# A change to a kernel

A Trainium2 kernel in Tile for eight cores. Each change is traced through the code before it is run; then its result is given, and at the end why.

## The inputs

From the reference program:

~~~python
kernel_name = 'mk_adj_resnorm_d2_adj_512_b29884'
def setup_float32(seed: int = 0):
    np.random.seed(seed)
    _w = jnp.asarray
    def _rec_inputs():
        import jax
        import jax.numpy as jnp
        _gk = jax.random.key(0)
        x = -0.0005207 + 1.001 * jax.random.normal(jax.random.fold_in(_gk, 1), (4096, 512), jnp.float32)
        _a = jax.random.bernoulli(jax.random.fold_in(_gk, 2), 0.0078125, (4096, 4096))
        _af = _a.astype(jnp.float32)
        adj = _af
        return x, adj
    x, adj = _rec_inputs()
    def _L0_gnn_setup():
        import jax, jax.numpy as jnp
        import numpy as np
        N = 4096
        IN = 512
        D = 128
        H = 4
        SLOPE = 0.2
        NEG = -1e+30
        key = jax.random.key(0)
        ks = jax.random.split(key, 8)
        stdv = 1.0 / np.sqrt(H * D)
        inputs = jax.random.normal(ks[0], (N, IN), jnp.float32)
        adjacency = jax.random.randint(ks[1], (N, N), 0, 2).astype(jnp.float32)
        weight = jax.random.uniform(ks[2], (IN, H * D), jnp.float32, -stdv, stdv)
        weight_u = jax.random.uniform(ks[3], (H, D, 1), jnp.float32, -1.0, 1.0)
        weight_v = jax.random.uniform(ks[4], (H, D, 1), jnp.float32, -1.0, 1.0)
        bias = jax.random.uniform(ks[5], (1, H * D), jnp.float32, -stdv, stdv)
        proj_w = jax.random.normal(ks[6], (IN, H * D), jnp.float32) * 0.02
        proj_b = jnp.zeros((H * D,), jnp.float32)
        return {'inputs': inputs, 'adjacency': adjacency, 'weight': weight, 'weight_u': weight_u, 'weight_v': weight_v, 'bias': bias, 'proj_w': proj_w, 'proj_b': proj_b}
    _L0_gnn_all = _L0_gnn_setup()
    _L0_gnn_in = {k: v for k, v in _L0_gnn_all.items() if k in ('weight', 'weight_u', 'weight_v', 'bias', 'proj_w', 'proj_b', )}
    del _L0_gnn_all
    def _L1_gnn_setup():
        import jax, jax.numpy as jnp
        import numpy as np
        N = 4096
        INPUT_DIM = 512
        KEY_DIM = 64
        OUT_DIM = 512
        N_HEADS = 8
        IDENTITY_BIAS = 0.01
        MASK_VAL = 1e+16
        def _xavier(key, shape, gain=np.sqrt(2.0)):
            std = gain * np.sqrt(2.0 / (shape[-2] + shape[-1]))
            return jax.random.normal(key, shape, dtype=jnp.float32) * np.float32(std)
        key = jax.random.key(0)
        kx, ka, kk, kq, kv, ko = jax.random.split(key, 6)
        node_matrix = jax.random.normal(kx, (N, INPUT_DIM), dtype=jnp.float32)
        adjacency_matrix = jax.random.bernoulli(ka, 0.01, (N, N)).astype(jnp.float32)
        Wks = _xavier(kk, (N_HEADS, INPUT_DIM, KEY_DIM))
        Wqs = _xavier(kq, (N_HEADS, INPUT_DIM, KEY_DIM))
        Wvs = _xavier(kv, (N_HEADS, INPUT_DIM, KEY_DIM))
        Wo = _xavier(ko, (N_HEADS, KEY_DIM, OUT_DIM))
        return {'node_matrix': node_matrix, 'adjacency_matrix': adjacency_matrix, 'Wks': Wks, 'Wqs': Wqs, 'Wvs': Wvs, 'Wo': Wo}
    _L1_gnn_all = _L1_gnn_setup()
    _L1_gnn_in = {k: v for k, v in _L1_gnn_all.items() if k in ('Wks', 'Wqs', 'Wvs', 'Wo', )}
    del _L1_gnn_all
    return {
        "x": x,
        "adj": adj,
        "L0_gnn_weight": _L0_gnn_in["weight"],
        "L0_gnn_weight_u": _L0_gnn_in["weight_u"],
        "L0_gnn_weight_v": _L0_gnn_in["weight_v"],
        "L0_gnn_bias": _L0_gnn_in["bias"],
        "L0_gnn_proj_w": _L0_gnn_in["proj_w"],
        "L0_gnn_proj_b": _L0_gnn_in["proj_b"],
        "L1_gnn_Wks": _L1_gnn_in["Wks"],
        "L1_gnn_Wqs": _L1_gnn_in["Wqs"],
        "L1_gnn_Wvs": _L1_gnn_in["Wvs"],
        "L1_gnn_Wo": _L1_gnn_in["Wo"],
    }
def setup_inputs():
    return {k: jnp.asarray(v).astype(jnp.bfloat16) for k, v in setup_float32(0).items()}
~~~

## The kernel

This version passes the check below. Lines that stand in the diff are not repeated here, as marked.

~~~python
import concourse.bass as bass
import concourse.tile as tile
from concourse import mybir
from concourse.bass import MemoryType
from concourse.masks import make_identity
AF = mybir.ActivationFunctionType
ALU = mybir.AluOpType
BF = mybir.dt.bfloat16
F32 = mybir.dt.float32
GROUPS = [list(range(8))]
ALL = ("core_a", "core_b", "hbm")
def input_shard_spec():
    return {"x": (ALL, None), "adj": (ALL, None)}
def kernel(tc, ins, outs):
    nc = tc.nc
# ... lines 16 to 274 stand in the diff
~~~

## The check

Each version is built for the chip and then run in the instruction-level simulator with its race detector on. The run must end, and the outputs must be finite and agree with the reference within bounds. A version can fail by a data race, a semaphore race, a deadlock, NaN or inf, wrong values, a read of memory that it has not written, or a refusal by the build. The simulator fills memory that was never written with NaN and refuses most reads of bytes that still belong to an earlier tile. Tile gives a tile its slot at its first write; tiles of one tag take their slots in the order in which the code first writes them, while other ready work may be reordered; a deadlock over slots is found when the kernel is built. The race detector takes semaphore waits and drains, with what follows from them, as order. Queue order serves between TensorE's matmuls and transposes, except in the row-tile case below; on another engine it does not order a compute instruction's write after an earlier compute instruction's read, whatever the distance. It also counts as data races, when nothing orders them, two engines on one PSUM bank and 32-partition quadrant, reads included; two matmuls from different row tiles of one tiling mode into one bank and quadrant; and two Pool instructions in which different Q7 cores both read or both write the same 16 partitions, the cores being counted from each operand's start partition. A wait on an engine's compute instruction covers its earlier compute instructions. Most reads of SBUF or PSUM bytes last written under another tensor's name are refused, padding included.

## Change 1, to the kernel above

~~~diff
--- before.py
+++ after.py
@@ -16,259 +16,448 @@
     out = outs[0]
     pid = nc.vector.partition_id()
     nc.scalar.preload_act_table_set("natural_log_exp_and_others")
+    V, S, G, PE = nc.vector, nc.scalar, nc.gpsimd, nc.tensor
     def bcast(dst, src, cc, sem):
         n = cc.remote_dma_broadcast_einops(dst, src, remote_sem=sem, repeat="R p f -> S p R f")
         cc.wait_inc(sem, n, acquire=[dst])
-    with tc.tile_pool(name="keep", bufs=1) as keep, tc.tile_pool(name="small", bufs=4) as small:
+    with (
+        tc.tile_pool(name="keep", bufs=1) as keep,
+        tc.tile_pool(name="small", bufs=4) as small,
+        tc.tile_pool(name="stage", bufs=4) as stage,
+        tc.tile_pool(name="pw", bufs=4) as pw,
+        tc.tile_pool(name="xb", bufs=2) as xb,
+        tc.tile_pool(name="pss", bufs=3, space=MemoryType.PSUM) as pss,
+        tc.tile_pool(name="pso", bufs=1, space=MemoryType.PSUM) as pso,
+    ):
+        def sp(dt, shape):
+            return pss.tile(shape, dt, name="s", tag="s")
         ident = keep.tile([128, 128], BF, name="ident")
         make_identity(nc, ident[:])
-        eyec = keep.tile([128, 128], BF, name="eyec")
-        nc.vector.tensor_scalar(eyec[:], ident[:], 1.010050167084168, None, ALU.mult)
-        adjT = keep.tile([128, 8, 4, 512], BF, name="adjT")
-        x1 = keep.tile([128, 4, 512], F32, name="x1")
+        xwt = keep.tile([128, 4160], BF, name="xw", tag="A")
+        xw = xwt[:, 0:4096].rearrange("p (t c f) -> p t c f", t=2, c=4)
+        x_sb, w_sb = xw[:, 0], xw[:, 1]
+        uvn = keep.tile([8, 128], BF, name="uvn")
+        bias = keep.tile([128, 512], BF, name="bias", tag="sa0")
+        pbias = keep.tile([128, 512], BF, name="pbias", tag="sa1")
+        pj = keep.tile([128, 4, 512], BF, name="pj", tag="C")
         wq = keep.tile([128, 4, 512], BF, name="wq")
         wk = keep.tile([128, 4, 512], BF, name="wk")
         wv = keep.tile([128, 4, 512], BF, name="wv")
         wo = keep.tile([128, 4, 512], BF, name="wo")
+        S.dma_start(out=w_sb, in_=ins["L0_gnn_weight"].rearrange("(c p) f -> p c f", p=128))
+        nc.sync.dma_start(out=x_sb, in_=ins["x"].rearrange("(c p) f -> p c f", p=128))
+        S.dma_start(out=uvn[0:4, :], in_=ins["L0_gnn_weight_u"].rearrange("h d o -> h (d o)"))
+        S.dma_start(out=uvn[4:8, :], in_=ins["L0_gnn_weight_v"].rearrange("h d o -> h (d o)"))
+        adjt = [stage.tile([128, 2, 4, 512], BF, name="adjn", tag="stage") for q in range(4)]
+        adjn = [adjt[r // 2][:, r % 2] for r in range(8)]
+        def load_adj(r):
+            nc.sync.dma_start(out=adjn[r], in_=ins["adj"][:, r * 512 : (r + 1) * 512].rearrange("(c p) f -> p c f", p=128))
+        load_adj(0)
+        load_adj(1)
+        nc.sync.dma_start(out=pj[:], in_=ins["L0_gnn_proj_w"].rearrange("(c p) f -> p c f", p=128))
+        S.dma_start(out=bias[:], in_=ins["L0_gnn_bias"].partition_broadcast(128) if False else ins["L0_gnn_bias"][:, :].to_broadcast([128, 512]))
+        S.dma_start(out=pbias[:], in_=ins["L0_gnn_proj_b"][:].unsqueeze(0).to_broadcast([128, 512]))
+        load_adj(2)
+        load_adj(3)
+        adjT = keep.tile([128, 8, 4, 512], BF, name="adjT")
+        x1 = keep.tile([128, 4, 512], F32, name="x1")
         qbd = keep.tile([128, 4, 4, 2, 128], BF, name="qbd")
         kown = keep.tile([128, 4, 4, 128], BF, name="kown")
         vown = keep.tile([128, 4, 8, 65], BF, name="vown")
-        ktall = [keep.tile([128, 8, 512], BF, name="ktall%d" % b) for b in range(4)]
-        nc.gpsimd.memset(qbd[:], 0.0)
-        nc.gpsimd.memset(vown[:, :, :, 64:65], 1.0)
+        eyec = keep.tile([128, 128], BF, name="eyec")
         epsc = keep.tile([128, 1], F32, name="epsc")
-        nc.vector.memset(epsc[:], 1e-5)
-        def layernorm(dst, src, dst2=None):
-            st = small.tile([128, 6], F32, name="st")
-            nc.vector.bn_stats(st[:], src)
-            mv = small.tile([128, 2], F32, name="mv")
-            nc.vector.bn_aggr(mv[:], st[:])
-            lnv = small.tile([128, 1], F32, name="lnv")
-            nc.scalar.activation(lnv[:], mv[:, 1:2], AF.Ln, bias=epsc[:, 0:1])
-            rstd = small.tile([128, 1], F32, name="rstd")
-            nc.scalar.activation(rstd[:], lnv[:], AF.Exp, scale=-0.5)
-            nc.vector.tensor_scalar(dst, src, mv[:, 0:1], rstd[:, 0:1], ALU.subtract, ALU.mult)
-        with (
-            tc.tile_pool(name="l0", bufs=1) as l0,
-            tc.tile_pool(name="adjs", bufs=3) as adjs,
-            tc.tile_pool(name="pw", bufs=4) as pw,
-            tc.tile_pool(name="psw", bufs=4, space=MemoryType.PSUM) as psw,
-            tc.tile_pool(name="psa", bufs=2, space=MemoryType.PSUM) as psa,
-        ):
-            x_sb = l0.tile([128, 4, 512], BF, name="x_sb")
-            w_sb = l0.tile([128, 4, 512], BF, name="w_sb")
-            pj = l0.tile([128, 4, 512], BF, name="pj")
-            uvn = l0.tile([8, 128], BF, name="uvn")
-            brow = l0.tile([2, 512], BF, name="brow")
-            nc.sync.dma_start(out=x_sb[:], in_=ins["x"].rearrange("(c p) f -> p c f", p=128))
-            nc.scalar.dma_start(out=w_sb[:], in_=ins["L0_gnn_weight"].rearrange("(c p) f -> p c f", p=128))
-            nc.scalar.dma_start(out=uvn[0:4, :], in_=ins["L0_gnn_weight_u"].rearrange("h d o -> h (d o)"))
-            nc.scalar.dma_start(out=uvn[4:8, :], in_=ins["L0_gnn_weight_v"].rearrange("h d o -> h (d o)"))
-            adjn = []
-            for r in range(8):
-                a = adjs.tile([128, 4, 512], BF, name="adjn")
-                nc.sync.dma_start(out=a[:], in_=ins["adj"][:, r * 512 : (r + 1) * 512].rearrange("(c p) f -> p c f", p=128))
-                adjn.append(a)
-                if r == 1:
-                    nc.sync.dma_start(out=pj[:], in_=ins["L0_gnn_proj_w"].rearrange("(c p) f -> p c f", p=128))
-                    nc.sync.dma_start(out=brow[0:1, :], in_=ins["L0_gnn_bias"][:, :])
-                    nc.sync.dma_start(out=brow[1:2, :], in_=ins["L0_gnn_proj_b"][:].unsqueeze(0))
-            for t, n in ((wk, "L1_gnn_Wks"), (wq, "L1_gnn_Wqs"), (wv, "L1_gnn_Wvs")):
-                for h in range(8):
-                    nc.sync.dma_start(out=t[:, :, h * 64 : (h + 1) * 64], in_=ins[n][h].rearrange("(c p) k -> p c k", p=128))
-            nc.sync.dma_start(out=wo[:], in_=ins["L1_gnn_Wo"].rearrange("(a e) k o -> (e k) a o", e=2))
-            def transpose4(dst, src_of, n=4):
-                ps = psw.tile([128, n, 128], BF, name="w")
-                for c in range(n):
-                    nc.tensor.transpose(ps[:, c, :], src_of(c), ident[:])
-                return ps
-            ones2 = l0.tile([2, 128], BF, name="ones2")
-            nc.vector.memset(ones2[:], 1.0)
-            xT = l0.tile([128, 4, 512], BF, name="xT")
+        zr = keep.tile([1, 512], BF, name="zr")
+        G.memset(qbd[:], 0.0)
+        G.memset(vown[:, :, :, 64:65], 1.0)
+        V.memset(epsc[:], 1e-5)
+        V.memset(zr[:], 0.0)
+        V.tensor_scalar(eyec[:], ident[:], 1.010050167084168, None, ALU.mult)
+        G.tensor_tensor(x1[:, 3, :], bias[:], pbias[:], ALU.add)
+        for b in range(3):
+            G.tensor_tensor(x1[:, b, :], x_sb[:, b, :], x1[:, 3, :], ALU.add)
+        G.tensor_tensor(x1[:, 3, :], x_sb[:, 3, :], x1[:, 3, :], ALU.add)
+        xwT = keep.tile([128, 2, 4, 512], BF, name="xwT", tag="B")
+        xT, wT = xwT[:, 0], xwT[:, 1]
+        def transposed(dst, src):
+            ps = sp(BF, [128, 4, 512])
             for kc in range(4):
-                ps = transpose4(None, lambda c: x_sb[:, c, kc * 128 : (kc + 1) * 128])
-                nc.vector.tensor_copy(xT[:, kc, :], ps[:].rearrange("p a b -> p (a b)"))
-            wT = l0.tile([128, 4, 512], BF, name="wT")
+                for c in range(4):
+                    PE.transpose(ps[:, kc, c * 128 : (c + 1) * 128], src[:, c, kc * 128 : (kc + 1) * 128], ident[:])
+            V.tensor_copy(dst[:, 0:2], ps[:, 0:2])
+            S.copy(dst[:, 2:4], ps[:, 2:4])
+        transposed(wT, w_sb)
+        transposed(xT, x_sb)
+        uvp = sp(BF, [128, 8])
+        PE.transpose(uvp[:], uvn[:], ident[0:8, 0:8])
+        uv = keep.tile([128, 8], BF, name="uv")
+        V.tensor_copy(uv[:], uvp[:])
+        wup = sp(F32, [128, 4, 4, 2])
+        for kc in range(4):
             for h in range(4):
-                ps = transpose4(None, lambda c: w_sb[:, c, h * 128 : (h + 1) * 128])
-                nc.scalar.copy(wT[:, h, :], ps[:].rearrange("p a b -> p (a b)"))
-            uvp = psw.tile([128, 8], BF, name="w")
-            nc.tensor.transpose(uvp[:], uvn[:], ident[0:8, 0:8])
-            uv = l0.tile([128, 8], BF, name="uv")
-            nc.vector.tensor_copy(uv[:], uvp[:])
-            wup = psw.tile([128, 4, 4, 2], F32, name="w")
+                PE.matmul(wup[:, kc, h, :], wT[:, h, kc * 128 : (kc + 1) * 128], uv[:, h::4], start=True, stop=True)
+        wu_hi = keep.tile([128, 4, 8], BF, name="wu_hi")
+        wu_lo = keep.tile([128, 4, 8], BF, name="wu_lo")
+        wupf = wup[:].rearrange("p a h t -> p a (h t)")
+        V.tensor_copy(wu_hi[:], wupf)
+        V.tensor_tensor(wu_lo[:], wupf, wu_hi[:], ALU.subtract)
+        fps = sp(F32, [128, 4, 4, 2])
+        for b in range(4):
             for kc in range(4):
-                for h in range(4):
-                    nc.tensor.matmul(wup[:, kc, h, :], wT[:, h, kc * 128 : (kc + 1) * 128], uv[:, h::4], start=True, stop=True)
-            wu_hi = l0.tile([128, 4, 8], BF, name="wu_hi")
-            wu_lo = l0.tile([128, 4, 8], BF, name="wu_lo")
-            wupf = wup[:].rearrange("p a h t -> p a (h t)")
-            nc.vector.tensor_copy(wu_hi[:], wupf)
-            nc.vector.tensor_tensor(wu_lo[:], wupf, wu_hi[:], ALU.subtract)
-            fps = psw.tile([128, 4, 4, 2], F32, name="w")
+                for wi, w in enumerate((wu_hi, wu_lo)):
+                    PE.matmul(
+                        fps[:, b].rearrange("p h t -> p (h t)"), xT[:, kc, b * 128 : (b + 1) * 128], w[:, kc, :],
+                        start=(kc == 0 and wi == 0), stop=(kc == 3 and wi == 1),
+                    )
+        h1own = keep.tile([128, 4, 4], F32, name="h1own")
+        e1own = keep.tile([128, 4, 4], F32, name="e1own")
+        h2own = keep.tile([128, 4, 4], F32, name="h2own")
+        g2own = keep.tile([128, 4, 4], BF, name="g2own")
+        f2c = keep.tile([128, 4, 4], F32, name="f2c")
+        S.activation(h1own[:], fps[:, :, :, 0], AF.Exp, scale=-0.8)
+        S.activation(e1own[:], fps[:, :, :, 0], AF.Exp)
+        S.activation(h2own[:], fps[:, :, :, 0], AF.Exp, scale=0.2)
+        V.tensor_scalar(f2c[:], fps[:, :, :, 1], 45.0, -45.0, ALU.min, ALU.max)
+        S.activation(g2own[:], f2c[:], AF.Exp, scale=0.8)
+        h1all = keep.tile([128, 8, 16], F32, name="h1all")
+        nh1 = keep.tile([128, 8, 16], F32, name="nh1")
+        vpt = [keep.tile([128, 8 * 774], BF, name="vpall%d" % h, tag="vp%d" % h) for h in range(4)]
+        vpall = [t[:].rearrange("p (r f) -> p r f", r=8) for t in vpt]
+        vpown = keep.tile([128, 4, 6, 129], BF, name="vpown", tag="vpown")
+        V.tensor_copy(vpown[:, :, 0:4, 128], e1own[:].rearrange("p b h -> p h b"))
+        V.tensor_copy(vpown[:, :, 4:6, 128], h2own[:, 2:4, :].rearrange("p b h -> p h b"))
+        g2 = keep.tile([128, 4, 512], BF, name="g2")
+        tasks = []
+        def run(g):
+            for _ in g:
+                pass
+        def tick():
+            for g in list(tasks):
+                if next(g, 1) == 1:
+                    tasks.remove(g)
+        def support(h):
+            ps = sp(F32, [128, 4, 128])
             for b in range(4):
                 for kc in range(4):
-                    for wi, w in enumerate((wu_hi, wu_lo)):
-                        nc.tensor.matmul(
-                            fps[:, b].rearrange("p h t -> p (h t)"), xT[:, kc, b * 128 : (b + 1) * 128], w[:, kc, :],
-                            start=(kc == 0 and wi == 0), stop=(kc == 3 and wi == 1),
+                    PE.matmul(ps[:, b, :], xT[:, kc, b * 128 : (b + 1) * 128], w_sb[:, kc, h * 128 : (h + 1) * 128], start=(kc == 0), stop=(kc == 3))
+            V.tensor_tensor(vpown[:, h, 0:4, 0:128], ps[:], e1own[:, :, h : h + 1].to_broadcast([128, 4, 128]), ALU.mult)
+            V.tensor_tensor(vpown[:, h, 4:6, 0:128], ps[:, 2:4], h2own[:, 2:4, h : h + 1].to_broadcast([128, 2, 128]), ALU.mult)
+        def g2row(h):
+            gp = sp(F32, [128, 512])
+            for b in range(4):
+                PE.matmul(gp[:, b * 128 : (b + 1) * 128], g2own[:, b, h : h + 1].to_broadcast([128, 128]), ident[:], start=True, stop=True)
+            yield
+            S.copy(g2[:, h, :], gp[:])
+        def adj_transpose(r):
+            ps = sp(BF, [128, 4, 512])
+            for b in range(4):
+                for c in range(4):
+                    PE.transpose(ps[:, b, c * 128 : (c + 1) * 128], adjn[r][:, c, b * 128 : (b + 1) * 128], ident[:])
+            yield
+            if r % 2 == 0:
+                V.tensor_copy(adjT[:, r], ps[:])
+            else:
+                S.copy(adjT[:, r], ps[:])
+        T = mybir.EngineType
+        order = tc.manual_schedule(engines={T.PE, T.Pool, T.SP, T.DVE, T.Activation})
+        order.__enter__()
+        t0 = x1
+        def base(b):
+            bp = sp(F32, [128, 512])
+            for kc in range(4):
+                PE.matmul(bp[:], xT[:, kc, b * 128 : (b + 1) * 128], pj[:, kc, :], start=(kc == 0), stop=(kc == 3))
+            yield
+            V.tensor_tensor(t0[:, b, :], t0[:, b, :], bp[:], ALU.add)
+        def l0_prep(h, rs, i0, ni, relu, poolm):
+            isl = slice(i0 * 128, (i0 + ni) * 128)
+            R = len(rs)
+            pt = pw.tile([128, R, 4, ni * 128], BF, name="ts", tag="ts")
+            for e, r in enumerate(rs):
+                for b in range(4):
+                    if b in relu:
+                        S.activation(pt[:, e, b, :], g2[:, h, isl], AF.Relu, bias=nh1[:, r, b * 4 + h : b * 4 + h + 1])
+                    else:
+                        V.tensor_scalar(pt[:, e, b, :], g2[:, h, isl], h1all[:, r, b * 4 + h : b * 4 + h + 1], None, ALU.max)
+            rsl = slice(rs[0], rs[0] + R)
+            if poolm:
+                G.tensor_tensor(pt[:, :, 3, :], pt[:, :, 3, :], adjT[:, rsl, 3, isl], ALU.mult)
+                V.tensor_tensor(pt[:, :, 0:3], pt[:, :, 0:3], adjT[:, rsl, 0:3, isl], ALU.mult)
+            else:
+                V.tensor_tensor(pt[:], pt[:], adjT[:, rsl, :, isl], ALU.mult)
+            return pt
+        def l0_extra(h, rs, acc, i0, ni, relu):
+            for r in rs:
+                for b in relu:
+                    for i in range(i0, i0 + ni):
+                        PE.matmul(
+                            acc[(i - i0) // 2][:, i % 2, :], adjT[:, r, b, i * 128 : (i + 1) * 128], vpall[h][:, r, (b + 2) * 129 : (b + 3) * 129],
+                            start=False, stop=False, skip_group_check=True,
                         )
-            h1own = l0.tile([128, 4, 4], F32, name="h1own")
-            e1own = l0.tile([128, 4, 4], F32, name="e1own")
-            g2own = l0.tile([128, 4, 4], BF, name="g2own")
-            nc.scalar.activation(h1own[:], fps[:, :, :, 0], AF.Exp, scale=-0.8)
-            nc.scalar.activation(e1own[:], fps[:, :, :, 0], AF.Exp)
-            nc.scalar.activation(g2own[:], fps[:, :, :, 1], AF.Exp, scale=0.8)
-            h1all = l0.tile([128, 8, 16], F32, name="h1all")
-            vpall = [l0.tile([128, 8, 516], BF, name="vpall%d" % h) for h in range(4)]
-            vpown = l0.tile([128, 4, 4, 129], BF, name="vpown")
-            with tc.collective(replica_groups=GROUPS, shared_outs=[h1all[:]], sems=1) as cc:
-                bcast(h1all[:], h1own[:].rearrange("p a b -> p (a b)"), cc, cc.sems[0])
-            nc.vector.tensor_copy(vpown[:, :, :, 128], e1own[:].rearrange("p b h -> p h b"))
+        def l0_main(h, e, r, acc, pt, i0, ni):
             for b in range(4):
-                sp = psw.tile([128, 4, 128], F32, name="w")
+                for i in range(i0, i0 + ni):
+                    PE.matmul(
+                        acc[(i - i0) // 2][:, i % 2, :], pt[:, e, b, (i - i0) * 128 : (i - i0 + 1) * 128], vpall[h][:, r, b * 129 : (b + 1) * 129],
+                        start=False, stop=(r == 7 and b == 3 and i % 2 == 1), skip_group_check=True,
+                    )
+        def l0_acc(a=None):
+            if a is None:
+                t = sp(F32, [128, 2, 512])
+                accs = [t[:, e, 0:258].rearrange("p (a b) -> p a b", a=2) for e in range(2)]
+            else:
+                accs = [pso.tile([128, 2, 129], F32, name="o%d" % e, tag="o%d" % e)[:] for e in a]
+            for t in accs:
+                PE.matmul(t.rearrange("p a b -> p (a b)"), zr[:, 0:128], zr[:, 0:258], start=True, stop=False, skip_group_check=True)
+            return accs
+        def l0_norm(h, acc, i0, delay):
+            for _ in range(delay):
+                yield
+            if h < 3:
+                rd = small.tile([128, 2], F32, name="rd")
+                V.tensor_scalar(rd[:], acc[:, :, 128], 1e-30, None, ALU.max)
+                V.reciprocal(rd[:], rd[:])
+                yield
+                sa = keep.tile([128, 2, 128], F32, name="sa", tag="sa%d" % (i0 // 2))
+                for e in range(2):
+                    S.mul(sa[:, e], acc[:, e, 0:128], rd[:, e : e + 1])
+                for _ in range(6 if h == 0 else 1):
+                    yield
+                sl = t0[:, i0 : i0 + 2, h * 128 : (h + 1) * 128]
+                G.tensor_tensor(sl, sl, sa[:], ALU.add)
+                return
+            rd = small.tile([128, 2], F32, name="rd")
+            V.tensor_scalar(rd[:], acc[:, :, 128], 1e-30, None, ALU.max)
+            V.reciprocal(rd[:], rd[:])
+            for e in range(2):
+                sl = t0[:, i0 + e, h * 128 : (h + 1) * 128]
+                V.scalar_tensor_tensor(sl, acc[:, e, 0:128], rd[:, e : e + 1], sl, ALU.mult, ALU.add)
+            for e in range(2):
+                g = project(i0 + e)
+                next(g)
+                tasks.append(g)
+        x1T = keep.tile([128, 4, 512], BF, name="x1T", tag="C")
+        def project(b):
+            src = t0[:, b, :]
+            bs = slice(b * 128, (b + 1) * 128)
+            st = small.tile([128, 6], F32, name="st")
+            V.bn_stats(st[:], src)
+            mv = small.tile([128, 2], F32, name="mv")
+            V.bn_aggr(mv[:], st[:])
+            rstd = small.tile([128, 1], F32, name="rstd")
+            S.activation(rstd[:], mv[:, 1:2], AF.Ln, bias=epsc[:, 0:1])
+            S.activation(rstd[:], rstd[:], AF.Exp, scale=-0.5)
+            yield
+            x1b = xb.tile([128, 512], BF, name="x1b")
+            V.tensor_scalar(x1b[:], src, mv[:, 0:1], rstd[:, 0:1], ALU.subtract, ALU.mult)
+            ps = sp(BF, [128, 4, 128])
+            for c in range(4):
+                PE.transpose(ps[:, c, :], x1b[:, c * 128 : (c + 1) * 128], ident[:])
+            yield
+            S.copy(x1T[:, :, bs], ps[:])
+            G.tensor_scalar(src, src, mv[:, 0:1], rstd[:, 0:1], ALU.subtract, ALU.mult)
+            kp = sp(F32, [128, 4, 128])
+            for hp in range(4):
                 for kc in range(4):
-                    nc.tensor.matmul(
-                        sp[:].rearrange("p a b -> p (a b)"), xT[:, kc, b * 128 : (b + 1) * 128], w_sb[:, kc, :],
-                        start=(kc == 0), stop=(kc == 3),
-                    )
-                nc.vector.tensor_tensor(vpown[:, :, b, 0:128], sp[:], e1own[:, b, :, None].to_broadcast([128, 4, 128]), ALU.mult)
-            with tc.collective(replica_groups=GROUPS, shared_outs=[v[:] for v in vpall], sems=4) as cc:
-                for h in range(4):
-                    bcast(vpall[h][:], vpown[:, h].rearrange("p a b -> p (a b)"), cc, cc.sems[h])
-            g2 = l0.tile([128, 4, 512], BF, name="g2")
-            for h in range(4):
-                gp = psw.tile([128, 512], F32, name="w")
-                for b in range(4):
-                    nc.tensor.matmul(gp[:, b * 128 : (b + 1) * 128], g2own[:, b, h : h + 1].to_broadcast([128, 128]), ident[:], start=True, stop=True)
-                nc.scalar.copy(g2[:, h, :], gp[:])
-            for r in range(8):
-                for bb in range(2):
-                    ps = psw.tile([128, 2, 512], BF, name="w")
-                    for b in range(2):
-                        for c in range(4):
-                            nc.tensor.transpose(
-                                ps[:, b, c * 128 : (c + 1) * 128], adjn[r][:, c, (bb * 2 + b) * 128 : (bb * 2 + b + 1) * 128], ident[:]
-                            )
-                    nc.scalar.copy(adjT[:, r, bb * 2 : bb * 2 + 2, :], ps[:])
-            t0 = l0.tile([128, 4, 512], F32, name="t0")
-            for b in range(4):
-                bp = psw.tile([128, 512], F32, name="w")
+                    PE.matmul(kp[:, hp, :], wk[:, kc, hp * 128 : (hp + 1) * 128], x1T[:, kc, bs], start=(kc == 0), stop=(kc == 3))
+            yield
+            S.copy(kown[:, b], kp[:])
+            send_k(b)
+            vp = sp(F32, [128, 512])
+            for kc in range(4):
+                PE.matmul(vp[:], x1T[:, kc, bs], wv[:, kc, :], start=(kc == 0), stop=(kc == 3))
+            yield
+            V.tensor_copy(vown[:, b, :, 0:64], vp[:].rearrange("p (h k) -> p h k", h=8))
+            send_v(b)
+            qp = sp(F32, [128, 4, 128])
+            for hp in range(4):
                 for kc in range(4):
-                    nc.tensor.matmul(bp[:], xT[:, kc, b * 128 : (b + 1) * 128], pj[:, kc, :], start=(kc == 0), stop=False)
-                for kc in range(4):
-                    nc.tensor.matmul(bp[:, kc * 128 : (kc + 1) * 128], xT[:, kc, b * 128 : (b + 1) * 128], ident[:], start=False, stop=False)
-                nc.tensor.matmul(bp[:], ones2[:], brow[:], start=False, stop=True)
-                nc.scalar.copy(t0[:, b, :], bp[:])
-            zr = l0.tile([1, 512], BF, name="zr")
-            nc.vector.memset(zr[:], 0.0)
-            for h in range(4):
-                acc = [psa.tile([128, 2, 129], F32, name="acc%d" % a) for a in range(2)]
-                for a in acc:
-                    nc.tensor.matmul(a[:].rearrange("p a b -> p (a b)"), zr[:, 0:128], zr[:, 0:258], start=True, stop=False, skip_group_check=True)
-                for r in range(8):
-                    ts = pw.tile([128, 4, 512], BF, name="ts")
-                    for b in range(4):
-                        nc.vector.tensor_scalar(ts[:, b, :], g2[:, h, :], h1all[:, r, b * 4 + h : b * 4 + h + 1], None, ALU.max)
-                    p = ts
-                    nc.vector.tensor_tensor(p[:], ts[:], adjT[:, r], ALU.mult)
-                    for b in range(4):
-                        for i in range(4):
-                            nc.tensor.matmul(
-                                acc[i // 2][:, i % 2, :], p[:, b, i * 128 : (i + 1) * 128], vpall[h][:, r, b * 129 : (b + 1) * 129],
-                                start=False, stop=(r == 7 and b == 3 and i % 2 == 1), skip_group_check=True,
-                            )
-                for i in range(4):
-                    a = acc[i // 2][:, i % 2, :]
-                    rd = small.tile([128, 1], F32, name="rd")
-                    nc.vector.tensor_scalar(rd[:], a[:, 128:129], 1e-30, None, ALU.max)
-                    nc.vector.reciprocal(rd[:], rd[:])
-                    sl = t0[:, i, h * 128 : (h + 1) * 128]
-                    nc.vector.scalar_tensor_tensor(sl, a[:, 0:128], rd[:, 0:1], sl, ALU.mult, ALU.add)
-            x1b = l0.tile([128, 4, 512], BF, name="x1b", tag="wT")
-            x1T = l0.tile([128, 4, 512], BF, name="x1T", tag="x_sb")
-            for b in range(4):
-                layernorm(x1[:, b, :], t0[:, b, :])
-                nc.scalar.copy(x1b[:, b, :], x1[:, b, :])
-                ps = transpose4(None, lambda c: x1b[:, b, c * 128 : (c + 1) * 128])
-                nc.vector.tensor_copy(x1T[:, :, b * 128 : (b + 1) * 128], ps[:])
+                    PE.matmul(qp[:, hp, :], wq[:, kc, hp * 128 : (hp + 1) * 128], x1T[:, kc, bs], start=(kc == 0), stop=(kc == 3))
+            yield
+            S.mul(qbd[0:64, b, :, 0, :], qp[0:64], 0.125)
+            S.mul(qbd[64:128, b, :, 1, :], qp[64:128], 0.125)
+        def send_support(h, cc):
+            support(h)
+            bcast(vpall[h], vpown[:, h].rearrange("p a b -> p (a b)"), cc, cc.sems[h + 1])
+            yield
+        PASSES = [(0, 0, 4, (0, 1)), (1, 0, 4, None), (2, 0, 4, (0, 1)), (3, 0, 2, None), (3, 2, 2, (1,))]
+        steps = [(k, (r,)) for k in range(3) for r in range(8)] + [(k, (r, r + 1)) for k in (3, 4) for r in range(0, 8, 2)]
+        accof, ps_, lead = {}, {}, [2]
+        def relu_of(k, rs):
+            if k < 2:
+                return (3,)
+            if k == 2:
+                return (2, 3) if rs[0] % 2 == 1 else (3,)
+            return (2, 3)
+        def prep(n):
+            if n < len(steps):
+                k, rs = steps[n]
+                h, i0, ni, _ = PASSES[k]
+                ps_[n] = l0_prep(h, rs, i0, ni, relu_of(k, rs), True)
+        def extra(n):
+            if n < len(steps):
+                k, rs = steps[n]
+                h, i0, ni, a = PASSES[k]
+                if rs[0] == 0:
+                    accof[k] = l0_acc(a)[0 : ni // 2]
+                l0_extra(h, rs, accof[k], i0, ni, relu_of(k, rs))
+        def l0_step(n):
+            k, rs = steps[n]
+            h, i0, ni, _ = PASSES[k]
+            upto = n + (2 if n >= 26 else 3)
+            for m in range(lead[0], upto):
+                prep(m)
+            lead[0] = max(lead[0], upto)
+            extra(n + 1)
+            pt = ps_.pop(n)
+            for e, r in enumerate(rs):
+                l0_main(h, e, r, accof[k], pt, i0, ni)
+                if h < 3 and r == 4:
+                    tasks.append(g2row(h + 1))
+                if k == 0 and r < 4:
+                    tasks.append(adj_transpose(r + 4))
+                if k == 1 and r < 4:
+                    tasks.append(base(r))
+                if r == 7:
+                    for a, acc in enumerate(accof[k]):
+                        tasks.append(l0_norm(h, acc, i0 + 2 * a, 1 if k < 3 else 0))
+                tick()
+        with tc.collective(replica_groups=GROUPS, shared_outs=[h1all[:]] + vpall, sems=5) as cc:
+            bcast(h1all[:], h1own[:].rearrange("p a b -> p (a b)"), cc, cc.sems[0])
+            support(0)
+            bcast(vpall[0], vpown[:, 0].rearrange("p a b -> p (a b)"), cc, cc.sems[1])
+            run(g2row(0))
+            for q in (2, 3):
+                for e in range(2):
+                    V.tensor_copy(adjt[q][0:1, e, 0, 0:1], vpown[0:1, 0, 5, 127:128])
+            for r in range(4, 8):
+                load_adj(r)
+            run(adj_transpose(0))
+            support(1)
+            bcast(vpall[1], vpown[:, 1].rearrange("p a b -> p (a b)"), cc, cc.sems[2])
+            V.tensor_scalar(nh1[:], h1all[:], -1.0, None, ALU.mult)
+            V.tensor_copy(wk[0:1, 0, 0:512:64], vpown[0:1, 1, 5, 120:128])
+            run(adj_transpose(1))
+            run(adj_transpose(2))
+            run(adj_transpose(3))
+            prep(0)
+            prep(1)
+            extra(0)
+            tasks.append(send_support(2, cc))
+            for n in range(8):
+                if n == 3:
+                    tasks.append(send_support(3, cc))
+                l0_step(n)
+        for t, n in ((wk, "L1_gnn_Wks"), (wv, "L1_gnn_Wvs"), (wq, "L1_gnn_Wqs")):
+            for h in range(8):
+                nc.sync.dma_start(out=t[:, :, h * 64 : (h + 1) * 64], in_=ins[n][h].rearrange("(c p) k -> p c k", p=128))
+        nc.sync.dma_start(out=wo[:], in_=ins["L1_gnn_Wo"].rearrange("(a e) k o -> (e k) a o", e=2))
+        ktall = [stage.tile([128, 8, 512], BF, name="ktall%d" % b, tag="stage") for b in range(4)]
+        vat = [keep.tile([128, 8 * 774], BF, name="vall%d" % b, tag="vp%d" % b) for b in range(3)]
+        vat.append(keep.tile([128, 4160], BF, name="vall3", tag="A"))
+        vall = [t[:, 0:4160].rearrange("p (r f) -> p r f", r=8) for t in vat]
+        cur = {}
+        def send_k(b):
+            cc = cur["cc"]
+            bcast(ktall[b][:], kown[:, b].rearrange("p a b -> p (a b)"), cc, cc.sems[b])
+        def send_v(b):
+            cc = cur["cc"]
+            bcast(vall[b], vown[:, b].rearrange("p a b -> p (a b)"), cc, cc.sems[4 + b])
+        def diagonal():
             for b in range(4):
                 d = adjT[:, bass.ds(pid, 1), b, b * 128 : (b + 1) * 128]
-                nc.vector.tensor_tensor(d, d, eyec[:].unsqueeze(1), ALU.max)
+                V.tensor_tensor(d, d, eyec[:].unsqueeze(1), ALU.max)
+        LAG = 4
+        units = [(i, b, r) for i in range(4) for b in range(4) for r in range(8)]
+        pms, accs, ss = {}, {}, {}
+        def score(t):
+            i, b, r = units[t]
+            s = ss[t] = sp(F32, [128, 8, 128])
             for hp in range(4):
-                kp = psw.tile([128, 512], F32, name="w")
-                for kc in range(4):
-                    nc.tensor.matmul(kp[:], wk[:, kc, hp * 128 : (hp + 1) * 128], x1T[:, kc, :], start=(kc == 0), stop=(kc == 3))
-                nc.scalar.copy(kown[:, :, hp, :], kp[:].rearrange("p (b j) -> p b j", b=4))
-            for hp in range(4):
-                qp = psw.tile([128, 512], F32, name="w")
-                for kc in range(4):
-                    nc.tensor.matmul(qp[:], wq[:, kc, hp * 128 : (hp + 1) * 128], x1T[:, kc, :], start=(kc == 0), stop=(kc == 3))
-                for e in range(2):
-                    s = slice(e * 64, e * 64 + 64)
-                    nc.vector.tensor_scalar(qbd[s, :, hp, e, :], qp[s, :].rearrange("p (b j) -> p b j", b=4), 0.125, None, ALU.mult)
-            for b in range(4):
-                vp = psw.tile([128, 512], F32, name="w")
-                for kc in range(4):
-                    nc.tensor.matmul(vp[:], x1T[:, kc, b * 128 : (b + 1) * 128], wv[:, kc, :], start=(kc == 0), stop=(kc == 3))
-                nc.vector.tensor_copy(vown[:, b, :, 0:64], vp[:].rearrange("p (h k) -> p h k", h=8))
-        with (
-            tc.tile_pool(name="l1", bufs=1) as l1,
-            tc.tile_pool(name="pw1", bufs=4) as pw1,
-            tc.tile_pool(name="fin", bufs=2) as fin,
-            tc.tile_pool(name="pss", bufs=3, space=MemoryType.PSUM) as pss,
-            tc.tile_pool(name="pso", bufs=1, space=MemoryType.PSUM) as pso,
-        ):
-            vall = [l1.tile([128, 8, 520], BF, name="vall%d" % b) for b in range(4)]
-            with tc.collective(replica_groups=GROUPS, shared_outs=[t[:] for t in ktall], sems=4) as cc:
-                for b in range(4):
-                    bcast(ktall[b][:], kown[:, b].rearrange("p a b -> p (a b)"), cc, cc.sems[b])
-            with tc.collective(replica_groups=GROUPS, shared_outs=[t[:] for t in vall], sems=4) as cc:
-                for b in range(4):
-                    bcast(vall[b][:], vown[:, b].rearrange("p a b -> p (a b)"), cc, cc.sems[b])
-            zr1 = l1.tile([1, 512], BF, name="zr1")
-            nc.vector.memset(zr1[:], 0.0)
-            for i in range(4):
-                acc = [pso.tile([128, 4, 65], F32, name="o%d" % a) for a in range(2)]
-                for a in acc:
-                    nc.tensor.matmul(a[:].rearrange("p a b -> p (a b)"), zr1[:, 0:128], zr1[:, 0:260], start=True, stop=False, skip_group_check=True)
-                for b in range(4):
-                    for r in range(8):
-                        s = pss.tile([128, 8, 128], F32, name="s")
-                        for hp in range(4):
-                            nc.tensor.matmul(
-                                s[:, 2 * hp : 2 * hp + 2, :].rearrange("p a b -> p (a b)"), ktall[b][:, r, hp * 128 : (hp + 1) * 128],
-                                qbd[:, i, hp].rearrange("p a b -> p (a b)"), start=True, stop=True,
-                            )
-                        p = pw1.tile([128, 8, 128], BF, name="p1")
-                        nc.scalar.activation(p[:], s[:], AF.Exp)
-                        pm = pw1.tile([128, 8, 128], BF, name="pm")
-                        nc.vector.tensor_tensor(pm[:], p[:], adjT[:, r, b, i * 128 : (i + 1) * 128].unsqueeze(1).to_broadcast([128, 8, 128]), ALU.mult)
-                        last = b == 3 and r == 7
-                        for h in range(8):
-                            nc.tensor.matmul(
-                                acc[h // 4][:, h % 4, :], pm[:, h, :], vall[b][:, r, h * 65 : (h + 1) * 65],
-                                start=False, stop=(last and h % 4 == 3), skip_group_check=True,
-                            )
-                ob = fin.tile([128, 8, 64], BF, name="ob")
+                PE.matmul(
+                    s[:, 2 * hp : 2 * hp + 2, :].rearrange("p a b -> p (a b)"), ktall[b][:, r, hp * 128 : (hp + 1) * 128],
+                    qbd[:, i, hp].rearrange("p a b -> p (a b)"), start=True, stop=True,
+                )
+        def expo(t):
+            if t % 2 == 0:
+                pms["tile"] = pw.tile([128, 2, 8, 128], BF, name="ts", tag="ts")
+            pms[t] = pms["tile"][:, t % 2]
+            S.activation(pms[t], ss.pop(t)[:], AF.Exp)
+        def mask(t):
+            i, b, r = units[t]
+            V.tensor_tensor(pms[t], pms[t], adjT[:, r, b, i * 128 : (i + 1) * 128].unsqueeze(1).to_broadcast([128, 8, 128]), ALU.mult)
+        def attend(t):
+            i, b, r = units[t]
+            if (b, r) == (0, 0):
+                accs[i] = [pso.tile([128, 4, 65], F32, name="o%d" % a, tag="o%d" % a) for a in range(2)]
+                for a in accs[i]:
+                    PE.matmul(a[:].rearrange("p a b -> p (a b)"), zr[:, 0:128], zr[:, 0:260], start=True, stop=False, skip_group_check=True)
+            last = (b, r) == (3, 7)
+            pm = pms.pop(t)
+            for h in range(8):
+                PE.matmul(
+                    accs[i][h // 4][:, h % 4, :], pm[:, h, :], vall[b][:, r, h * 65 : (h + 1) * 65],
+                    start=False, stop=(last and h % 4 == 3), skip_group_check=True,
+                )
+            if last:
+                fin = keep.tile([128, 3096], BF, name="fin", tag="vpown")
+                ob = fin[:, 0:512].rearrange("p (a b) -> p a b", a=8)
                 for a in range(2):
+                    acc = accs[i][a]
                     rd = small.tile([128, 4], F32, name="rd4")
-                    nc.vector.reciprocal(rd[:], acc[a][:, :, 64])
-                    nc.vector.tensor_tensor(ob[:, 4 * a : 4 * a + 4, :], acc[a][:, :, 0:64], rd[:, :, None].to_broadcast([128, 4, 64]), ALU.mult)
-                obf = ob[:].rearrange("p a b -> p (a b)")
-                tp = pss.tile([128, 4, 128], BF, name="s")
-                for c in range(4):
-                    nc.tensor.transpose(tp[:, c, :], obf[:, c * 128 : (c + 1) * 128], ident[:])
-                oT = fin.tile([128, 4, 128], BF, name="oT")
-                nc.vector.tensor_copy(oT[:], tp[:])
-                yp = pss.tile([128, 512], F32, name="s")
-                for c in range(4):
-                    nc.tensor.matmul(yp[:], oT[:, c, :], wo[:, c, :], start=(c == 0), stop=(c == 3))
-                y = fin.tile([128, 512], F32, name="y")
-                nc.vector.tensor_tensor(y[:], yp[:], x1[:, i, :], ALU.add)
-                yb = fin.tile([128, 512], BF, name="yb")
-                layernorm(yb[:], y[:])
-                fa = fin.tile([128, 8, 512], BF, name="fa")
-                with tc.collective(replica_groups=GROUPS, shared_outs=[fa[:]], sems=1) as cc:
-                    bcast(fa[:], yb[:], cc, cc.sems[0])
-                nc.sync.dma_start(out=out.rearrange("(r b p) f -> p b r f", r=8, b=4)[:, i], in_=fa[:])
+                    V.reciprocal(rd[:], acc[:, :, 64])
+                    V.tensor_tensor(ob[:, 4 * a : 4 * a + 4, :], acc[:, :, 0:64], rd[:, :, None].to_broadcast([128, 4, 64]), ALU.mult)
+                tasks.append(finish_rows(i, fin))
+        def finish_rows(i, fin):
+            obf, oT, yb, y = fin[:, 0:512], fin[:, 512:1024], fin[:, 1024:1536], fin[:, 1536:2560].bitcast(F32)
+            yield
+            tp = sp(BF, [128, 512])
+            for c in range(4):
+                PE.transpose(tp[:, c * 128 : (c + 1) * 128], obf[:, c * 128 : (c + 1) * 128], ident[:])
+            yield
+            V.tensor_copy(oT, tp[:])
+            yield
+            yp = sp(F32, [128, 512])
+            for c in range(4):
+                PE.matmul(yp[:], oT[:, c * 128 : (c + 1) * 128], wo[:, c, :], start=(c == 0), stop=(c == 3))
+            yield
+            V.tensor_tensor(y, yp[:], x1[:, i, :], ALU.add)
+            st = small.tile([128, 6], F32, name="st")
+            V.bn_stats(st[:], y)
+            mv = small.tile([128, 2], F32, name="mv")
+            V.bn_aggr(mv[:], st[:])
+            rstd = small.tile([128, 1], F32, name="rstd")
+            S.activation(rstd[:], mv[:, 1:2], AF.Ln, bias=epsc[:, 0:1])
+            S.activation(rstd[:], rstd[:], AF.Exp, scale=-0.5)
+            yield
+            V.tensor_scalar(yb, y, mv[:, 0:1], rstd[:, 0:1], ALU.subtract, ALU.mult)
+            fa = keep.tile([128, 8, 512], BF, name="fa", tag="B")
+            with tc.collective(replica_groups=GROUPS, shared_outs=[fa[:]], sems=1) as cc:
+                bcast(fa[:], yb, cc, cc.sems[0])
+            nc.sync.dma_start(out=out.rearrange("(r b p) f -> p b r f", r=8, b=4)[:, i], in_=fa[:])
+        for n in range(8, 24):
+            l0_step(n)
+        n_units = len(units)
+        def l1_step(t):
+            if t < n_units:
+                score(t)
+            if 0 <= t - 1 < n_units:
+                expo(t - 1)
+            if t == 2:
+                diagonal()
+            if 0 <= t - 2 < n_units:
+                mask(t - 2)
+            if t >= LAG:
+                attend(t - LAG)
+            tick()
+        with tc.collective(replica_groups=GROUPS, shared_outs=[t[:] for t in ktall] + vall, sems=8) as cc:
+            cur["cc"] = cc
+            for n in range(24, 32):
+                l0_step(n)
+            t0_ = 0
+            while tasks:
+                l1_step(t0_)
+                t0_ += 1
+        for t in range(t0_, n_units + LAG):
+            l1_step(t)
+        while tasks:
+            tick()
+        order.__exit__(None, None, None)
~~~

### Trace

1. Hunks, in order.
- Pools: `keep`(1), `small`(4), `stage`(4), `pw`(4), `xb`(2), `pss`(3), `pso`(1) replace the nested pools.
- Tags `A`, `B`, `C`, `sa0/1`, `vp0..3`, `vpown`, `stage` and `ts` are now shared by layers 0 and 1.
- Loads: adjacency in four paired tiles; biases by broadcast DMA.
- `x1` doubles as `t0`. `vpown` grows to six blocks. `nh1`, `h2own` and the Relu split are new.
- `manual_schedule` covers five engines, with generators in `tasks`.
- Two collectives (5 and 8 sems) stay open over compute; `fa` is opened four times.
- Layer 1 is software pipelined with `LAG = 4`.

2. Space, in bytes per partition.
- `keep`: ident 256, A 8320, uvn 256, sa0+sa1 2048, C 4096, four weights 16384, adjT 32768, x1 8192, qbd 8192, kown 4096, vown 4160, eyec 256, epsc 32, zr 1024, B 8192, uv 32, wu 128, five small exps 288, h1all+nh1 1024, vp 4×12384 = 49536, vpown 6192, g2 4096. Total 159568.
- `small`: 5 tags × 4 × 32 = 640. `stage`: 4×8192 = 32768. `pw`: 4×4096 = 16384. `xb`: 2048.
- Sum 211408 against about 208 KiB, so about 1584 bytes remain.
- PSUM: `s` is at most 4096 bytes, two banks × 3 = 6, plus o0 and o1: exactly 8.

3. Does the Relu split keep the values? `max(g2,h1) = relu(g2-h1)+h1`. The missing part is h1·e1·V = exp(0.2f1)·V, and `h2own` has `scale=0.2`. `support` writes blocks 4:6 from `ps[:, 2:4]`, and `l0_extra` reads `(b + 2) * 129`, so b=2 takes block 4 and b=3 block 5. Column 128 gets e1 and h2 by the two copies before. `relu_of(k, rs)` is called with the same arguments in `prep` and `extra`, so the sets agree. No subtraction of large terms remains after the Relu. The values hold.

4. Residual: `x1[:,3]` first holds bias+pbias, blocks 0–2 add it to x, and block 3 is updated last. `base` adds x@pj in pass 1 (r<4), and the norms add head outputs. All blocks hold their full sum before `project`, which needs head 3. `project` reads `src` for `x1b`, then normalises it in place on Pool; `finish_rows` reads `x1[:, i]` far later. All Pool operands start at partition 0, so each core keeps its own 16 partitions.

5. Is `adjT[r]` written before it is read? Rows 0–3 are run before the loop. Step 0 preps 2 and its tick transposes row 4. Tick 1 copies row 4, and step 2 preps 4. Tick 4 copies row 7, and step 5 preps 7. `g2row(1)` is issued at n=4 and copied at n=5, and prep(8) comes in step 6. For head 3: n=20 and 21, with prep(24) in step 22. Every writer precedes its reader.

6. Could the `s` slots deadlock? Pass 1's accumulator takes an `s` slot at `extra(8)` in step 7 and holds it to about tick 17. `base` uses one slot per tick, evacuated a tick later before the next base allocates; g2row at n=12 does likewise. A strict ring would stall here, but Tile allocates from a free pool. Pass 3 holds one from step 23 to step 27 with no other persistent holder. Its norm releases it on DVE before the projects' first PE writes.

7. Entry to layer 1: s0, ps2, ps3 fill three slots. Score(1) waits for `expo(0)`, which ACT reaches without any later PE result. Then kp2 and kp3 take the slots freed by the S copies emitted before them, and score(2) waits for `expo(1)`. The same pattern holds for vp and qp. No cycle. `o0/o1`: pass 2 allocates in step 15, after pass 0's muls at tick 9; pass 4 takes o1 in step 27; attend(0) comes at t=4, after the last norm.

8. `pw`: at most three tiles live, the new one included, in L0 (n, n+1, n+2). In L1, unit u's tile is allocated at step u+1 and the attends reach u-4 by step u, so two older pairs live. Four slots suffice. `small`: two projects at once use two `mv`. `sa0`: pass 0's Pool add is emitted at tick 15 and pass 1's muls at tick 17.

9. Are rows sent before use? The projects of rows 0 and 1 begin at step 27's last tick; K is sent in step 29, then V, and qbd is done by step 30. Rows 2 and 3 send K at t=2 and V at t=3; units of b=2 begin at t=16. `diagonal` at t=2 precedes `mask(0)` in the same step. wk, wv, wq and wo loads precede their readers; the dummy write to `wk` is overwritten under the same name.

10. Can a peer's write hit a live tile? `vall0..2` take vp0..vp2, whose last reads (main of step 23) are emitted before the second collective opens. `vall3` takes A, last read by support(3) at n=3. `ktall` takes the stage tiles, last transposed at n=3. `fa` takes B, last read by base(3). `vall` reads stay inside 0:4160, all of it broadcast data (8×520). The collective's internal handshake is not printed; every broadcast is followed by `wait_inc(... acquire=[dst])`, and sems indices 0–4, 0–7 and 0 fit. Each core sends before it waits, in the same order on all, so no cross-core cycle follows from printed lines.

11. PSUM banks. `transposed` gives V `ps[:, 0:2]` (2048 bytes, bank 0) and S the other bank. `fps` is read by both S and V, which Tile's bank tracker serialises. In `l0_norm`, S.mul depends on V's `rd`, and the two accumulators sit in separate banks. Several groups in one bank (support, kp, qp, fps) run one after another; the Trainium skill's PSUM page says `first_mm` clears bits and not data, so finished groups survive. The accumulators are opened by one zero matmul over all 258 or 260 columns, and the rest use `start=False`.

12. Operands: Pool never touches PSUM. No DVE op has two PSUM inputs. SBUF pairs start at partition 0. `y` begins at byte 3072, aligned for fp32. bf16 PSUM writes are PE transposes with even runs. Relu belongs to every activation set, by the skill's ScalarE page.

13. Weighing: no fault was found. The riskiest access is the remote write of `vall[0..2]` into the vp slots, closed by `shared_outs` plus the readers all being emitted before step 24. Next come the thin SBUF margin and the unseen behaviour of waits under `manual_schedule`, where a deadlock would be the likeliest failure. The forecast is a pass.

Verdict before the run: it passes the check (chance of passing: 77 in 100).

### Result

The version passed the check.

## Why change 1 passed

A near version deadlocked:

~~~text
concourse.bass_interp.DeadlockException: Deadlock detected!
Tile sa_1180 (needed by I-1181, InstActivation from kernel.py::221) is waiting for a slot of tag 'sa0' of pool 'keep' (bufs=1); all of that tag's slots are held by sa_884.
If the tiles on a line above must be live at the same time, raise bufs= for their tag or give some of them another tag.
Core 0, ins I-1182, InstActivation from kernel.py::221 deadlocked waiting for instruction I-1181, InstActivation from kernel.py::221 to start in instruction I-1182
Core 0, ins I-1184, InstActivation from kernel.py::221 deadlocked waiting for instruction I-1181, InstActivation from kernel.py::221 to start in instruction I-1184
[cut]
~~~

From that version to this one (the hunks that bear on the fault; 9 others are left out):

~~~diff
--- before.py
+++ after.py
@@ -220,5 +220,5 @@
                 for e in range(2):
                     S.mul(sa[:, e], acc[:, e, 0:128], rd[:, e : e + 1])
-                for _ in range(9 if h == 0 else 1):
+                for _ in range(6 if h == 0 else 1):
                     yield
                 sl = t0[:, i0 : i0 + 2, h * 128 : (h + 1) * 128]
~~~

The place most easily broken is the single `sa0` slot (`keep` has `bufs=1`), which head 0 and head 1 both write in `l0_norm`.

Pass 0's norm is queued at n=7, so its `S.mul(sa[:, e], ...)` comes at tick 9. Pass 1's is queued at n=15 and multiplies at tick 17. The slot comes free only after `G.tensor_tensor(sl, sl, sa[:], ALU.add)`.

With `range(6 if h == 0 else 1)` the yields fill ticks 9 to 14 and the add is emitted at tick 15, two before the new write. The near version had `range(9 if h == 0 else 1)`: yields at 9 to 17, add at tick 18. Its message fits: an InstActivation, I-1181, waits for a slot of tag 'sa0' held by sa_884. That sa_884 is head 0's tile and sa_1180 head 1's is likely.

The likely ring: that multiply blocks later ScalarE work, such as the Relu of `l0_prep`, which feeds the Pool multiply ahead of the Pool add that would free the slot. The rule: with one slot, the old tile's last reader must not wait, directly or through its queue, for the new tile's first write or for work behind that write.

On a chip. No chip run of this version is shown, and a pass in the simulator leaves that open.

The trace in hindsight. The forecast was right. Step 8 decided it: "Pool add is emitted at tick 15" and "pass 1's muls at tick 17" both recount correctly. Step 13 ranked `vall` as riskiest, though the near version broke at `sa0`.

Step 2 is false: "vpown 6192" is 193.5 units of 32 bytes, so with the padding that the step applies to `epsc` and `uv` it is 6208. "Sum 211408" becomes 211424, and "1584 bytes remain" shrinks by the same 16. "Total 159568" likewise becomes 159584. The space conclusion stands.

Step 1 is false in part: `sa0/1` and `vp3` are not shared by layers 0 and 1. The first two hold the biases and then the `sa` tiles of layer 0, and layer 1 takes only `vp0` to `vp2`, with `vall3` in `A`. Step 10 names the right tags, so the forecast did not rest on this.

Step 10 rested on the collective's internal handshake, which is not printed. The run settles that doubt for the simulator, and also the step 13 doubt about waits under `manual_schedule`.

To carry over. When a delayed reader and the next pass's writer share a one-slot tag under a fixed issue order, count in which tick each is emitted: the old tile's last read must come before the new tile's first write if it waits, directly or through its queue, for work behind that write.
